# A change to a kernel

A Trainium2 kernel in raw Bass. Each change is traced through the code before it is run; then its result is given, and at the end why.

## The inputs

From the reference program:

~~~python
kernel_name = 'mk_adj_resnorm_d2_adj_r2_625ab3'
~~~

The reference program's inputs, by name, type and shape:

~~~text
x: float32 [8, 1024, 256]
adj: float32 [8, 1024, 1024]
L0_gnn_W1: float32 [512, 256]
L0_gnn_b1: float32 [512]
L0_gnn_gamma: float32 [512]
L0_gnn_beta: float32 [512]
L0_gnn_W2: float32 [256, 512]
L0_gnn_b2: float32 [256]
L1_gnn_W: float32 [256, 512]
~~~

## The kernel

This version passes the check below. Parts that the changes do not touch are left out, as marked.

~~~python
from contextlib import ExitStack
import concourse.bass as bass
from concourse import mybir
F32 = mybir.dt.float32
F32R = mybir.dt.float32r
BF16 = mybir.dt.bfloat16
ALU = mybir.AluOpType
ACT = mybir.ActivationFunctionType
P = 128
NORM_EPS = 1e-5
DEG_EPS = 1e-6
TINY = 1.1754944e-38
# ... lines 13 to 21 stand in the diff
    "VM": (5, 1, 3, 5, 1, 3, 5, 1),
    "L": (2, 3, 4, 5, 0, 1, 2, 3),
}
SPLIT = 4096.0
# ... lines 26 to 39 stand in the diff
    DH = W1.shape[0]
    NT = C // P
    ND = D // P
    NH = DH // P
    CH = 512
    NCH = C // CH
    assert NCH == 2 and NT == 8 and ND == 2 and NH == 4
    Q = 32
    NB = P // Q
    RB = C // NB
# ... lines 50 to 55 stand in the diff
    def add_set(name, part):
        tb = TRANSPOSE_BANKS[0 if name == "bW2" else len(set_of) % 2]
        set_of[name, part] = tb, sum(other == tb for other, _ in set_of.values())
# ... lines 59 to 72 left out
    turn = [0]
    def add_job(stage, tile):
        if stage in PRODUCT_BANKS:
            bank = PRODUCT_BANKS[stage][tile]
        else:
            bank = TRANSPOSE_BANKS[turn[0] % 2]
            turn[0] += 1
        bank_of[stage, tile] = bank
        nth[stage, tile] = fills[bank]
        fills[bank] += 1
    for e in range(NT):
# ... lines 84 to 98 stand in the diff
    for i in range(NT + 1):
        if i < NT:
            add_job("TX", i)
# ... lines 102 to 107 left out
    with ctx:
        at = [(nc.sbuf_base + 63) // 64 * 64]
        def place(name, shape, dt, offset=None):
            n = 4 if dt != BF16 else 2
            for d in shape[1:]:
                n *= d
            if offset is None:
                offset = at[0]
                at[0] += (n + 63) // 64 * 64
            return nc.alloc_sbuf_tensor_at(name, shape, dt, offset=offset), offset, offset + (n + 63) // 64 * 64
        raw, raw_at, _ = place("raw", [P, NT, C], F32)
        H, H_at, _ = place("H", [P, NT, C], F32R)
        adjT, _, _ = place("adjT", [P, NT, C], F32)
        HT, HT_at, _ = place("HT", [P, NT, C], F32R)
        x_hi, _, _ = place("x_hi", [P, NT, DP], F32R)
        x_lo, x_lo_at, _ = place("x_lo", [P, NT, D], F32R)
        m_hi, m_hi_at, _ = place("m_hi", [P, NT, D], F32R)
        m_lo, m_lo_at, _ = place("m_lo", [P, NT, D], F32R)
        x_in, _, _ = place("x_in", [P, NT, D], F32)
        xres, xres_at, _ = place("xres", [P, NT, D], F32)
        w_row, _, _ = place("w_row", [P, C], F32)
# ... lines 129 to 152 stand in the diff
        assert nxt <= x_lo_at + 4 * NT * D
        WL_cross = [x_hi[:, 2 * d:2 * d + 2, 0:D] for d in range(ND)]
        x1_high = [x_hi[:, 2 * ND + n, 0:D] for n in range(X1_SLOTS)]
        x1_low, _, nxt = place("x1_low", [P, X1_SLOTS, D], F32R, H_at + 4 * C * X1_IN_H)
        x1_cross, _, nxt = place("x1_cross", [P, X1_SLOTS, D], F32R, nxt)
        assert nxt <= H_at + 4 * C * NT and 2 * ND + X1_SLOTS <= NT
        W1n, _, nxt = place("W1n", [P, NH, D], F32, m_hi_at)
        W2n, _, nxt = place("W2n", [P, ND, DH], F32, nxt)
# ... lines 161 to 173 stand in the diff
        assert NT >= 2 * NH and at[0] <= nc.sbuf_usable_end, (at[0], nc.sbuf_usable_end)
        psum = ctx.enter_context(nc.psum_tensor("bank", [P, N_BANKS, 512], F32))
        banks = [psum[:, n, :] for n in range(N_BANKS)]
        def sem(name):
            return ctx.enter_context(nc.semaphore(name))
        bank_full = [sem(f"bank_full{n}") for n in range(N_BANKS)]
        bank_empty = [sem(f"bank_empty{n}") for n in range(N_BANKS)]
        raw_loaded = [sem(f"raw_loaded{n}") for n in range(NT // 2)]
        adjB_loaded = [sem(f"adjB_loaded{n}") for n in range(NT)]
        first_rows_loaded = [sem(f"first_rows_loaded{n}") for n in range(NT)]
        first_x_loaded = [sem(f"first_x_loaded{n}") for n in range(NT // 2)]
        adjT_ready, first_x_hi = (sem(n) for n in ("adjT_ready", "first_x_hi"))
        x_loaded, w_loaded, W2_loaded, W1_loaded, WL_loaded, gamma_loaded, beta_loaded, bias_loaded, table_loaded = (
# ... lines 187 to 192 stand in the diff
        q_hi_done, q_split, y_ones = (sem(n) for n in ("q_hi_done", "q_split", "y_ones"))
# ... lines 194 to 202 stand in the diff
            sem(n) for n in ("WL_high_done", "WL_scaled", "WL_low_done", "WL_cross_done"))
        x1_high_done, x1_scaled, x1_cross_done = (sem(n) for n in ("x1_high_done", "x1_scaled", "x1_cross_done"))
        shift_1_done, shift_o_done, mean_1_scaled, mean_o_scaled = (
            sem(n) for n in ("shift_1_done", "shift_o_done", "mean_1_scaled", "mean_o_scaled"))
        deg_done, rdeg_done, o_done, sum_done = (sem(n) for n in ("deg_done", "rdeg_done", "o_done", "sum_done"))
        norms = ("h", "1", "o")
        stats_done = sem("stats_done")
# ... lines 210 to 216 stand in the diff
            return banks[bank_of[stage, tile]]
        def full(stage, tile, b):
            n = bank_of[stage, tile]
            return bank_full[n], b * fills[n] + (setup_fills[n] + nth[stage, tile] + 1)
        def emptied(stage, tile, b):
            n = bank_of[stage, tile]
            return bank_empty[n], b * fills[n] + (setup_empties[n] + nth[stage, tile] + 1)
        def free(stage, tile, b):
            n = bank_of[stage, tile]
            return bank_empty[n], b * fills[n] + (setup_empties[n] + nth[stage, tile])
        def set_full(name, part):
            tb, turn = set_of[name, part]
            return bank_full[tb], turn + 1
        def set_empty(name, part):
            tb, turn = set_of[name, part]
            return bank_empty[tb], turn + 1
        def set_bank(name, part):
            return banks[set_of[name, part][0]]
        def fills_bank(ins, stage, tile):
            ins.then_inc(bank_full[bank_of[stage, tile]], 1)
        def empties_bank(ins, stage, tile):
            ins.then_inc(bank_empty[bank_of[stage, tile]], 1)
# ... lines 239 to 242 left out
        def store_run(queue, t, a):
            n = a * RB + t * Q
            queue.dma_start(out[B - 1, n:n + Q, :], xres[a * Q:(a + 1) * Q, t, :]).then_inc(out_stored, 16)
        block = ctx.enter_context(nc.Block())
        @block.sync
        def _(sp):
# ... lines 249 to 257 stand in the diff
                                     .rearrange("(t r) e -> r t e", r=Q)).then_inc(raw_loaded[j], 16)
            def load_first_rows(t):
                sp.dma_start(raw[:, t, :], adj[0, t * P:(t + 1) * P, :]).then_inc(first_rows_loaded[t], 16)
# ... lines 261 to 286 left out
            sp.dma_start(W1n[:, :, :], W1.rearrange("(t p) d -> p t d", p=P)).then_inc(W1_loaded, 16)
            load_first_rows(7)
# ... lines 289 to 299 stand in the diff
                    load_x(b + 1)
                    load_graph(b + 1)
                    for t in range(NT):
                        sp.wait_ge(H_ready, (b + 1) * NT + t + 1)
# ... lines 304 to 323 left out
            sp.wait_ge(out_stored, OUT_0 + OUT_B * (B - 2) + 16 * NB * (NT // 2 + 1))
        @block.gpsimd
        def _(pool):
            nc.gpsimd.memset(ident[:, :], 0.0).then_inc(ident_zero, 1)
# ... lines 328 to 333 stand in the diff
                                    base=0, pattern=[[-1, P]], channel_multiplier=1).then_inc(ident_ready, 1)
            def split_x(b):
                pool.wait_ge(x_hi_done, b)
# ... lines 337 to 346 stand in the diff
                add_b2(b)
            def add_b2(b):
# ... lines 349 to 352 left out
            def shift_of(norm, which, rstd, shift, scaled, done, i, b):
                pool.wait_ge(rstd_done[norm], b * NT + i + 1)
                nc.gpsimd.tensor_tensor(shift[:, i:i + 1], mv[:, which, i, 0:1], rstd[:, i:i + 1], ALU.mult)                  .then_inc(scaled, 1)
# ... lines 356 to 365 stand in the diff
                                            ALU.subtract).then_inc(q_split, 1)
                for d in range(ND):
# ... lines 368 to 395 left out
        @block.scalar
        def _(act):
# ... lines 398 to 403 stand in the diff
                act.wait_ge(x_loaded, b * IN_B)
                nc.scalar.activation(x_hi[:, :, 0:D], x_in[:, :, :], ACT.Copy).then_inc(x_hi_done, 1)
            def split_first_x_hi(j):
                act.wait_ge(first_x_loaded[j], 16)
                nc.scalar.activation(x_hi[:, 2 * j:2 * j + 2, 0:D], x_in[:, 2 * j:2 * j + 2, :], ACT.Copy)\
                  .then_inc(first_x_hi, 1)
            def take_weight(name, part, target):
                act.wait_ge(*set_full(name, part))
                nc.scalar.activation(target, set_bank(name, part)[:, :], ACT.Copy)\
                  .then_inc(bank_empty[set_of[name, part][0]], 1)
            def scale_W2(part):
# ... lines 415 to 423 stand in the diff
                act.wait_ge(rBe_ready, b * NT + (e + 1 if stage == "S1" else NT))
                nc.scalar.activation(m_hi[:, e, :], bank(stage, e)[:, 0:D], ACT.Identity, scale=rBe[:, e:e + 1])\
                  .then_inc(m_hi_done, 1)
            def root(norm, which, std, i, b):
                act.wait_ge(var_done[norm], b * NT + i + 1)
                nc.scalar.activation(std[:, i:i + 1], mv[:, which, i, 1:2], ACT.Sqrt, bias=eps_c)\
                  .then_inc(std_done[norm], 1)
# ... lines 431 to 435 left out
            def take_set(name, part):
                if name == "W1":
                    take_weight("W1", part, W1T[:, part, :])
                elif name == "WL":
                    take_weight("WL", part, WLT[:, part, :])
                elif name == "W2":
# ... lines 442 to 448 stand in the diff
                take_adjT(c, 0)
                if c in BETWEEN:
# ... lines 451 to 456 left out
                if c == NT - 2:
                    for d in range(ND):
                        act.wait_ge(*set_empty("W1", d))
                        nc.scalar.activation(W1_high[:, d, :], W1T[:, d, :], ACT.Copy, scale=ROUND_DOWN)\
                          .then_inc(W1_high_done, 1)
            for e in range(NT):
# ... lines 463 to 513 stand in the diff
                for d in range(ND):
                    nc.scalar.activation(WL_high[:, d, :], WLT[:, d, :], ACT.Copy, scale=ROUND_DOWN)\
                      .then_inc(WL_high_done, 1)
                for d in range(ND):
                    nc.scalar.activation(WL_cross[d], WLT[:, d, :].rearrange("p (a c) -> p a c", a=2), ACT.Copy,
                                         scale=ROUND_DOWN / SPLIT).then_inc(WL_scaled, 1)
                def centre_rows(norm, rstd, shift, done, i):
                    act.wait_ge(done, b * NT + i + 1)
                    nc.scalar.activation(xres[:, i, :], xres[:, i, :], ACT.Identity,
                                         scale=rstd[:, i:i + 1], bias=shift[:, i:i + 1]).then_inc(normed[norm], 1)
# ... lines 524 to 530 left out
                for i in range(NT):
                    root("1", 1, std_1, i, b)
                    if i > 0:
                        centre_rows("1", rstd_1, shift_1, shift_1_done, i - 1)
# ... lines 535 to 540 stand in the diff
                        centre_rows("1", rstd_1, shift_1, shift_1_done, NT - 1)
                    act.wait_ge(*full("V", i, b))
                    empties_bank(nc.scalar.activation(yv[:, i, 0:2 * D], bank("V", i)[:, :], ACT.Copy,
                                                      scale=1.0 + 1.0 / SPLIT), "V", i)
# ... lines 545 to 550 stand in the diff
                        for a in range(NB // 2, NB):
                            store_run(act, NT - 2, a)
                    root("o", 2, std_o, i, b)
# ... lines 554 to 566 left out
        def _(dve):
# ... lines 568 to 575 left out
            def sum_Dn(c, b, into, loaded):
# ... lines 577 to 581 left out
                nc.vector.scalar_tensor_tensor(out=into[:, :], in0=raw[:, c, :], scalar=0.0, in1=w_row[:, :],
                                               op0=ALU.not_equal, op1=ALU.mult,
                                               accum_out=dn[:, c:c + 1]).then_inc(dn_ready, 1)
            def build_rDn(b):
# ... lines 586 to 598 stand in the diff
            def centre(norm, which, rows, rstd, i, b):
                dve.wait_ge(rstd_done[norm], b * NT + i + 1)
                nc.vector.tensor_scalar(rows, rows, mv[:, which, i, 0:1], rstd[:, i:i + 1],
                                        ALU.subtract, ALU.mult).then_inc(normed[norm], 1)
            def moments(norm, which, src, i, b):
                nc.vector.bn_stats(stats[:, i, :], src)
                dve.drain()
                nc.vector.bn_aggr(mv[:, which, i, :], stats[:, i, :]).then_inc(var_done[norm], 1)
# ... lines 607 to 688 left out
            for e in range(N_SIDE, NT):
                take_rBe(e, 0)
                sum_Dn(4 + e - N_SIDE, 0, unread, (first_rows_loaded[4 + e - N_SIDE], 16))
                take_m_lo("S1", e, 0, e)
            for t in range(4 + NT - N_SIDE, NT):
# ... lines 694 to 761 stand in the diff
                    take_m_lo("S3", e, b, NT + e)
                next_Dn((NT - 1,), unread)
# ... lines 764 to 839 left out
        def _(pe):
            mm = nc.tensor.matmul
            pe.wait_ge(ident_ready, 1)
            def transpose_four(name, part, four):
                tb, turn = set_of[name, part]
                if turn > 0:
                    pe.wait_ge(bank_empty[tb], turn)
                for j, src in enumerate(four):
                    last = nc.tensor.transpose(banks[tb][:, j * P:(j + 1) * P], src, ident[:, :])
                last.then_inc(bank_full[tb], 1)
# ... lines 850 to 873 left out
            def s1_step(e, c, b):
# ... lines 875 to 877 left out
                for n, args in enumerate((hi, lo) if c < NT - 1 else (lo, hi)):
                    last = mm(*args, start=(c == 0 and n == 0), stop=(c == NT - 1 and n == 1))
# ... lines 880 to 883 left out
            def transpose_set(name, part):
# ... lines 885 to 891 left out
                elif name == "W2":
                    pe.wait_ge(W2_loaded, 16)
# ... lines 894 to 907 stand in the diff
                transpose_adj(c, 0)
# ... lines 909 to 922 left out
            for e in range(N_SIDE, NT):
                pe.wait_ge(*free("S1", e, 0))
                for c in range(NT):
# ... lines 926 to 932 stand in the diff
                        job = ch * ND + d
                        if k == 0:
                            pe.wait_ge(*free("S2", job, b))
                        for n, m in enumerate((m_hi, m_lo)):
                            last = mm(bank("S2", job)[:, :], m[:, k, d * P:(d + 1) * P],
                                      HT[:, k, ch * CH:(ch + 1) * CH], start=(k == 0 and n == 0),
                                      stop=(k == NT - 1 and n == 1))
                        if k == NT - 1:
                            fills_bank(last, "S2", job)
                for k in range(NT):
                    pe.wait_ge(HT_ready, b * NT + max(NT // NCH, k + 1))
# ... lines 944 to 993 stand in the diff
                    for d in range(ND):
                        last = nc.tensor.transpose(bank("TX", i)[:, d * P:(d + 1) * P],
# ... lines 996 to 1036 left out
def kernel(**inputs):
# ... lines 1038 to 1043 left out
    for name in _INS:
        a = _np.ascontiguousarray(inputs[name])
        arrays[f"in_{name}_dram"] = a
        args.append(nc.dram_tensor(f"in_{name}_dram", a.shape, _mybir.dt.from_np(a.dtype), kind="ExternalInput").ap())
    shape = inputs['x'].shape
    args.append(nc.dram_tensor("out_0_dram", shape, _mybir.dt.from_np(_np.dtype('float32')),
# ... lines 1050 to 1053 left out
~~~

## The check

Each version is built for the chip and then run in the instruction-level simulator with its race detector on. The run must end, and the outputs must be finite and agree with the reference within bounds. A version can fail by a data race, a semaphore race, a deadlock, NaN or inf, wrong values, a read of memory that it has not written, or a refusal by the build. The simulator fills memory that was never written with NaN and refuses most reads of bytes that still belong to an earlier tile.

## Change 1, to the kernel above

~~~diff
--- before.py
+++ after.py
@@ -13,9 +13,9 @@
 PRODUCT_BANKS = {
     "S1": (0, 1, 2, 3, 4, 5, 7, 6),
     "S2": (2, 3, 4, 5),
-    "P": (0, 1, 0, 1, 0, 1, 0, 1),
-    "M": (2, 3, 2, 3, 2, 3, 2, 3),
-    "Q": (4, 5, 4, 5, 4, 5, 4, 5),
+    "P": (0, 6, 2, 0, 6, 4, 2, 0),
+    "M": (1, 7, 3, 1, 7, 5, 3, 1),
+    "Q": (6, 7, 4, 5, 6, 7, 4, 5),
     "S3": (0, 1, 2, 3, 4, 5, 0, 1),
     "S4": (2, 3, 4, 5, 0, 1, 2, 3),
     "V": (4, 0, 2, 4, 0, 2, 4, 0),
@@ -26,14 +26,13 @@
 ROUND_DOWN = 1.0 - 0.5 / SPLIT
 TRANSPOSE_BANKS = (6, 7)
 N_BANKS = 8
-SECOND_CHUNK = {0: (0, 1, 2, 3), 1: (4, 5), 2: (6, 7)}
-LAG_T = 2
-LAG_Q = 3
-H_SLOTS = 3
+Q_FIRST = 5
+T_SLOTS = 3
 FIRST_DN_AT = (4, 6)
 X1_SLOTS = 3
 H_EARLY = 5
 X1_IN_H = 6
+DN_IN_Q = {5: (0,), 6: (1,)}
 DN_BEFORE = {4: (4,), 5: (5,), 7: (6,)}
 def graph_net(nc, x, adj, W1, b1, gamma, beta, W2, b2, WL, out):
     B, C, D = x.shape
@@ -50,6 +49,8 @@
     assert RB == Q * NT
     DP = D + 2
     YP = 2 * D + 1
+    NJ = NCH * NH
+    NSQ = NCH * (NH - 1)
     BETWEEN = {1: ("gamma",), NT - 3: ("W1", "W1"), NT - 2: ("W2", "W2"), NT - 1: ("WL", "WL")}
     N_SIDE = TRANSPOSE_BANKS[0]
     set_of = {}
@@ -84,15 +85,11 @@
         add_job("S1", e)
     for j in range(NCH * ND):
         add_job("S2", j)
-    for s in range(NT + LAG_Q):
-        if s < NT:
-            add_job("M", s)
-            add_job("P", s)
-        if 0 <= s - LAG_Q < NT - 1:
-            add_job("Q", s - LAG_Q)
-        if 0 <= s - LAG_T < NT:
-            add_job("TH", s - LAG_T)
-    add_job("Q", NT - 1)
+    for j in range(NJ):
+        add_job("P", j)
+        add_job("M", j)
+    for i in range(NT):
+        add_job("Q", i)
     for stage in ("S3", "S4"):
         for e in range(NT):
             add_job(stage, e)
@@ -129,24 +126,27 @@
         W1_high, _, _ = place("W1_high", [P, ND, DH], F32R)
         W1_low, _, _ = place("W1_low", [P, ND, DH], F32R)
         W1_cross, _, _ = place("W1_cross", [P, ND, DH], F32R)
-        gW2T, _, _ = place("gW2T", [P, NH, D], F32)
+        gW2T, _, _ = place("gW2T", [P, NH, D + 1], F32)
         WLT, _, _ = place("WLT", [P, ND, 2 * D], F32)
-        b1_row, _, _ = place("b1_row", [P, DH], F32)
+        ssum_0, _, _ = place("ssum_0", [P, CH], F32)
         b2_row, _, _ = place("b2_row", [P, D], F32)
         bW2_row, _, _ = place("bW2_row", [P, D], F32)
         q_f32, q_at, _ = place("q_f32", [P, 2, D], F32)
         ident, _, _ = place("ident", [P, P], F32)
         small, _, _ = place("small", [P, 24, NT], F32)
         z_high, _, nxt = place("z_high", [P, ND, C], F32R, raw_at)
+        z_f32, _, _ = place("z_f32", [P, ND, C], F32, nxt)
         z_low, _, nxt = place("z_low", [P, ND, C], F32R, nxt)
         z_cross, _, nxt = place("z_cross", [P, ND, C], F32R, nxt)
-        hrow, _, nxt = place("hrow", [P, H_SLOTS, DH], F32, nxt)
-        xnT, _, nxt = place("xnT", [P, NH, P], F32, nxt)
+        hpre, hpre_at, nxt = place("hpre", [P, T_SLOTS, CH], F32, nxt)
+        ssum_1, _, nxt = place("ssum_1", [P, CH], F32, nxt)
+        ssum = (ssum_0, ssum_1)
+        hT, _, _ = place("hT", [P, NH, C], F32, m_hi_at)
         assert nxt <= raw_at + 4 * NT * C
         adjB, _, _ = place("adjB", [P, NT, NB, RB], F32, raw_at)
         yv, _, nxt = place("yv", [P, NT, YP], F32, HT_at)
         o_f32, _, nxt = place("o_f32", [P, 2, D], F32, nxt)
-        unread_Q, _, _ = place("unread_Q", [P, C], BF16, m_lo_at + 4 * D * (NT - 2))
+        unread_Q, _, _ = place("unread_Q", [P, C], BF16, hpre_at + 4 * CH * (T_SLOTS - 1))
         unread, _, _ = place("unread", [P, C], BF16, q_at)
         WL_high, _, nxt = place("WL_high", [P, ND, 2 * D], F32R, x_lo_at)
         WL_low, _, nxt = place("WL_low", [P, ND, 2 * D], F32R, nxt)
@@ -161,13 +161,16 @@
         WLn, _, nxt = place("WLn", [P, ND, 2 * D], F32, nxt)
         beta_row, _, nxt = place("beta_row", [P, DH], F32, nxt)
         bW2_wide, _, nxt = place("bW2_wide", [P, ND, P], F32, nxt)
-        gamma_n, _, _ = place("gamma_n", [P, P], F32, nxt)
+        gamma_n, _, nxt = place("gamma_n", [P, P], F32, nxt)
+        mean_n, _, nxt = place("mean_n", [P, P], F32, nxt)
+        assert nxt <= m_lo_at + 4 * NT * D and m_lo_at == m_hi_at + 4 * NT * D
+        W2_mean = ssum_0[:, 0:D]
         W1T, _, _ = place("W1T", [P, ND, DH], F32, xres_at)
         def col(n):
             return small[:, n, :]
         (dn, dn_pos, dn_safe, dn_inv, rDn, be_safe, rBe, deg_safe, rdeg, std_h, rstd_h, std_1, rstd_1,
-         std_o, rstd_o, gb, rDn_main, rDn_cross, shift_h, shift_1, shift_o) = (col(n) for n in (*range(16), *range(18, 23)))
-        gamma_c, bW2_c, eps_c = gb[:, 0:NH], gb[:, NH:NH + ND], small[:, 16, 0:1]
+         std_o, rstd_o, gb, shift_1, shift_o) = (col(n) for n in (*range(16), 18, 19))
+        gamma_c, b1_c, bW2_c, eps_c = gb[:, 0:NH], gb[:, NH:2 * NH], small[:, 20, 0:ND], small[:, 16, 0:1]
         zero_c = small[:, 23, 0:1]
         stats, _, _ = place("stats", [P, NT, 6], F32)
         mv, _, _ = place("mv", [P, 3, NT, 2], F32)
@@ -187,6 +190,8 @@
             sem(n) for n in ("x_loaded", "w_loaded", "W2_loaded", "W1_loaded", "WL_loaded",
                               "gamma_loaded", "beta_loaded", "bias_loaded",
                               "table_loaded"))
+        row_stored, row_loaded = sem("row_stored"), sem("row_loaded")
+        rDn_dram = nc.dram_tensor("rDn_row", [C], F32)
         ident_zero, ident_ready, zero_ready, eps_ready, ones_ready, x_split, x_hi_done, xb_part, xb_ready = (
             sem(n) for n in ("ident_zero", "ident_ready", "zero_ready", "eps_ready", "ones_ready", "x_split", "x_hi_done",
                              "xb_part", "xb_ready"))
@@ -194,9 +199,12 @@
         H_ready, HT_ready, dn_ready, rDn_part, rDn_ready = (
             sem(n) for n in ("H_ready", "HT_ready", "dn_ready", "rDn_part", "rDn_ready"))
         be_done, rBe_ready, m_hi_done = (sem(n) for n in ("be_done", "rBe_ready", "m_hi_done"))
-        relu_done = sem("relu_done")
-        z_high_done, z_high_scaled, z_cross_done, shift_done = (
-            sem(n) for n in ("z_high_done", "z_high_scaled", "z_cross_done", "shift_done"))
+        relu_done, squared, squares_summed, msq_done = (
+            sem(n) for n in ("relu_done", "squared", "squares_summed", "msq_done"))
+        mean_ready, unit_ready, W2_mean_done, W2_centred = (
+            sem(n) for n in ("mean_ready", "unit_ready", "W2_mean_done", "W2_centred"))
+        z_high_done, z_high_scaled, z_low_done, z_cross_done = (
+            sem(n) for n in ("z_high_done", "z_high_scaled", "z_low_done", "z_cross_done"))
         W1_high_done, W1_low_done, W1_cross_done = (
             sem(n) for n in ("W1_high_done", "W1_low_done", "W1_cross_done"))
         WL_high_done, WL_scaled, WL_low_done, WL_cross_done = (
@@ -210,7 +218,7 @@
         var_done = {n: sem(f"var_done_{n}") for n in norms}
         std_done = {n: sem(f"std_done_{n}") for n in norms}
         rstd_done = {n: sem(f"rstd_done_{n}") for n in norms}
-        normed = {n: sem(f"normed_{n}") for n in norms}
+        normed = {n: sem(f"normed_{n}") for n in ("1", "o")}
         W2T_scaled, bW2_summed, bW2_wide_done = sem("W2T_scaled"), sem("bW2_summed"), sem("bW2_wide_done")
         out_stored = sem("out_stored")
         def bank(stage, tile):
@@ -249,9 +257,10 @@
             def load_graph(b):
                 for j in range(NT // 2):
                     if j == 0:
-                        sp.wait_ge(*full("P", NT - 1, b - 1))
+                        sp.wait_ge(*full("M", NJ - 1, b - 1))
                     elif j == NT // 2 - 1:
                         sp.wait_ge(*full("Q", NT - 1, b - 1))
+                        sp.wait_ge(dn_ready, b * NT + len(DN_IN_Q))
                     for a in range(NB):
                         sp.dma_start(raw[a * Q:(a + 1) * Q, 2 * j:2 * j + 2, :],
                                      adj[b, a * RB + 2 * j * Q:a * RB + (2 * j + 2) * Q, :]
@@ -289,11 +298,10 @@
             sp.dma_start(W2n[:, :, :], W2.rearrange("(t p) d -> p t d", p=P)).then_inc(W2_loaded, 16)
             sp.dma_start(beta_row[:, :], beta.partition_broadcast(P)).then_inc(beta_loaded, 16)
             sp.dma_start(WLn[:, :, :], WL.rearrange("(t p) d -> p t d", p=P)).then_inc(WL_loaded, 16)
-            sp.dma_start(b1_row[:, :], b1.partition_broadcast(P)).then_inc(bias_loaded, 16)
             sp.dma_start(b2_row[:, :], b2.partition_broadcast(P)).then_inc(bias_loaded, 16)
             def graph(b, more, first):
                 if more:
-                    sp.wait_ge(dn_ready, b * NT + NT)
+                    sp.wait_ge(*emptied("S2", NCH * ND - 1, b))
                     load_w(b + 1)
                     sp.wait_ge(xb_ready, b * NT + NT)
                     sp.wait_ge(x_split, b * NT + NT)
@@ -328,6 +336,8 @@
             nc.gpsimd.memset(x_hi[:, :, D:DP].bitcast(F32), 1.0).then_inc(ones_ready, 1)
             nc.gpsimd.memset(eps_c, NORM_EPS).then_inc(eps_ready, 1)
             nc.gpsimd.memset(zero_c, 0.0).then_inc(zero_ready, 1)
+            nc.gpsimd.memset(mean_n[:, :], 1.0 / DH).then_inc(mean_ready, 1)
+            nc.gpsimd.memset(gW2T[:, :, D:D + 1], 1.0 / DH).then_inc(unit_ready, 1)
             pool.wait_ge(zero_ready, 1)
             pool.wait_ge(ident_zero, 1)
             nc.gpsimd.affine_select(out=ident[:, :], in_=ident[:, :], compare_op=ALU.not_equal, fill=1.0,
@@ -337,10 +347,11 @@
                 for t in range(NT):
                     nc.gpsimd.tensor_tensor(x_lo[:, t, :], x_in[:, t, :], x_hi[:, t, 0:D].bitcast(F32), ALU.subtract)\
                       .then_inc(x_split, 1)
-            for j in range(NT // 2):
-                pool.wait_ge(first_x_loaded[j], 16)
-            pool.wait_ge(bias_loaded, 16 * 2)
-            pool.wait_ge(z_cross_done, ND)
+            pool.wait_ge(W2_mean_done, 1)
+            for k in range(NH):
+                nc.gpsimd.tensor_tensor(gW2T[:, k, 0:D], gW2T[:, k, 0:D], W2_mean, ALU.subtract).then_inc(W2_centred, 1)
+            pool.wait_ge(bias_loaded, 16)
+            pool.wait_ge(rDn_ready, 1)
             def residual(b):
                 for t in range(NT):
                     nc.gpsimd.tensor_tensor(xres[:, t, :], x_in[:, t, :], x_in[:, t, :], ALU.add).then_inc(xb_part, 1)
@@ -356,10 +367,19 @@
                 pool.wait_ge(scaled, b * NT + i + 1)
                 nc.gpsimd.tensor_tensor(shift[:, i:i + 1], zero_c, shift[:, i:i + 1], ALU.subtract).then_inc(done, 1)
             def graph(b, more):
-                for d in range(ND):
-                    pool.wait_ge(*emptied("S2", ND + d, b))
-                    nc.gpsimd.tensor_tensor(z_cross[:, d, CH:2 * CH], z_high[:, d, CH:2 * CH].bitcast(F32),
-                                            z_low[:, d, CH:2 * CH].bitcast(F32), ALU.subtract).then_inc(z_cross_done, 1)
+                for ch in range(NCH):
+                    cols = slice(ch * CH, (ch + 1) * CH)
+                    for d in range(ND):
+                        pool.wait_ge(z_low_done, b * (NCH * ND) + ch * ND + d + 1)
+                        nc.gpsimd.tensor_tensor(z_cross[:, d, cols], z_high[:, d, cols].bitcast(F32),
+                                                z_low[:, d, cols].bitcast(F32), ALU.subtract).then_inc(z_cross_done, 1)
+                for j in range(NJ):
+                    if j % NH > 0:
+                        pool.wait_ge(squared, b * NJ + j + 1)
+                        if j % NH > 1:
+                            pool.wait_ge(squares_summed, b * NSQ + j // NH * (NH - 1) + j % NH - 1)
+                        nc.gpsimd.tensor_tensor(ssum[j // NH][:, :], ssum[j // NH][:, :], hpre[:, j % T_SLOTS, :], ALU.add)\
+                          .then_inc(squares_summed, 1)
                 for i in range(NT):
                     pool.wait_ge(q_hi_done, b * NT + i + 1)
                     nc.gpsimd.tensor_tensor(x_lo[:, i, :], q_f32[:, i % 2, :], x_hi[:, i, 0:D].bitcast(F32),
@@ -398,6 +418,7 @@
             act.dma_start(x_in[:, 0:2, :], x[0, 0:2 * P, :].rearrange("(t p) d -> p t d", p=P))\
                .then_inc(first_x_loaded[0], 16)
             act.dma_start(gamma_n[0:NH, :], gamma.rearrange("(k p) -> k p", p=P)).then_inc(gamma_loaded, 16)
+            act.dma_start(gamma_n[NH:2 * NH, :], b1.rearrange("(k p) -> k p", p=P)).then_inc(gamma_loaded, 16)
             act.wait_ge(eps_ready, 1)
             nc.scalar.activation(small[:, 17, 0:1], eps_c, ACT.Sqrt).then_inc(table_loaded, 1)
             def split_x_hi(b):
@@ -415,9 +436,9 @@
                 act.wait_ge(*set_empty("gamma", 0))
                 act.wait_ge(*set_full("W2", part))
                 k = 2 * part
-                nc.scalar.activation(gW2T[:, k, :], set_bank("W2", part)[:, 0:D], ACT.Copy,
+                nc.scalar.activation(gW2T[:, k, 0:D], set_bank("W2", part)[:, 0:D], ACT.Copy,
                                      scale=gamma_c[:, k:k + 1]).then_inc(W2T_scaled, 1)
-                nc.scalar.activation(gW2T[:, k + 1, :], set_bank("W2", part)[:, D:2 * D], ACT.Copy,
+                nc.scalar.activation(gW2T[:, k + 1, 0:D], set_bank("W2", part)[:, D:2 * D], ACT.Copy,
                                      scale=gamma_c[:, k + 1:k + 2]).then_inc(bank_empty[set_of["W2", part][0]], 1)
             def take_m_hi(stage, e, b, n):
                 act.wait_ge(*full(stage, e, b))
@@ -442,7 +463,7 @@
                     scale_W2(part)
                 else:
                     act.wait_ge(*set_full("gamma", 0))
-                    nc.scalar.activation(gamma_c, set_bank("gamma", 0)[:, 0:NH], ACT.Copy)\
+                    nc.scalar.activation(gb, set_bank("gamma", 0)[:, 0:2 * NH], ACT.Copy)\
                       .then_inc(bank_empty[set_of["gamma", 0][0]], 1)
             split_first_x_hi(0)
             for c in range(NT):
@@ -463,51 +484,63 @@
                 take_m_hi("S1", e, 0, e)
                 if e == 0:
                     act.wait_ge(*set_full("bW2", 0))
+                    nc.scalar.activation(W2_mean, set_bank("bW2", 0)[:, D:2 * D], ACT.Copy).then_inc(W2_mean_done, 1)
                     nc.scalar.activation(bW2_row[:, :], set_bank("bW2", 0)[:, 0:D], ACT.Copy)\
                       .then_inc(bank_empty[set_of["bW2", 0][0]], 1)
             act.wait_ge(W1_low_done, ND)
             nc.scalar.activation(xres[:, :, :], x_in[:, :, :], ACT.Copy, scale=2.0).then_inc(xb_part, NT)
+            def store_rDn(b):
+                act.wait_ge(rDn_ready, b + 1)
+                act.wait_ge(row_loaded, b * 16)
+                act.dma_start(rDn_dram.rearrange("(t p) -> p t", p=P), rDn, allow_slow_non_contiguous=True).then_inc(row_stored, 16)
+            def load_rDn_row(b):
+                act.wait_ge(row_stored, b * 16 + 16)
+                act.dma_start(w_row[:, :], rDn_dram[:].partition_broadcast(P)).then_inc(row_loaded, 16)
+            act.wait_ge(rDn_ready, 1)
+            act.dma_start(rDn_dram.rearrange("(t p) -> p t", p=P), rDn, allow_slow_non_contiguous=True).then_inc(row_stored, 16)
+            load_rDn_row(0)
             def graph(b, more):
                 def take_z_high(ch, d):
                     cols = slice(ch * CH, (ch + 1) * CH)
-                    act.wait_ge(*full("S2", ch * ND + d, b))
-                    nc.scalar.activation(z_high[:, d, cols], bank("S2", ch * ND + d)[:, :], ACT.Copy,
+                    act.wait_ge(*emptied("S2", ch * ND + d, b))
+                    nc.scalar.activation(z_high[:, d, cols], z_f32[:, d, cols], ACT.Copy,
                                          scale=ROUND_DOWN).then_inc(z_high_done, 1)
-                    nc.scalar.activation(z_cross[:, d, cols], bank("S2", ch * ND + d)[:, :], ACT.Copy,
+                    nc.scalar.activation(z_cross[:, d, cols], z_f32[:, d, cols], ACT.Copy,
                                          scale=SPLIT * ROUND_DOWN).then_inc(z_high_scaled, 1)
-                def centre_h(i):
-                    act.wait_ge(shift_done, b * NT + i + 1)
-                    nc.scalar.activation(hrow[:, i % H_SLOTS, :], hrow[:, i % H_SLOTS, :], ACT.Identity,
-                                         scale=rstd_h[:, i:i + 1], bias=shift_h[:, i:i + 1])\
-                      .then_inc(normed["h"], 1)
+                def add_b1(j):
+                    act.wait_ge(*full("P", j, b))
+                    if j >= T_SLOTS and (j - T_SLOTS) % NH > 0:
+                        act.wait_ge(squares_summed, b * NSQ + (j - T_SLOTS) // NH * (NH - 1) + (j - T_SLOTS) % NH)
+                    elif j >= T_SLOTS:
+                        act.wait_ge(relu_done, b * NJ + j - T_SLOTS + 1)
+                    empties_bank(nc.scalar.activation(hpre[:, j % T_SLOTS, :], bank("P", j)[:, :], ACT.Identity,
+                                                      scale=1.0 + 1.0 / SPLIT, bias=b1_c[:, j % NH:j % NH + 1]), "P", j)
+                def take_relu(j):
+                    act.wait_ge(*emptied("M", j, b))
+                    nc.scalar.activation(hT[:, j % NH, j // NH * CH:(j // NH + 1) * CH], hpre[:, j % T_SLOTS, :], ACT.Relu)\
+                      .then_inc(relu_done, 1)
+                def square_mean(i):
+                    act.wait_ge(*full("Q", i, b))
+                    nc.scalar.activation(mv[:, 0, i, 0:1], bank("Q", i)[:, D:D + 1], ACT.Square).then_inc(msq_done, 1)
                 def take_x_hi(i):
                     act.wait_ge(*emptied("Q", i, b))
                     nc.scalar.activation(x_hi[:, i, 0:D], q_f32[:, i % 2, :], ACT.Copy).then_inc(q_hi_done, 1)
                 act.wait_ge(HT_ready, b * NT + NT)
                 act.wait_ge(dn_ready, b * NT + NT)
-                take_z_high(0, 0)
-                take_z_high(0, 1)
-                for s in range(NT + LAG_Q):
-                    if s == max(SECOND_CHUNK):
-                        take_z_high(1, 0)
-                    if 0 <= s - 1 < NT:
-                        root("h", 0, std_h, s - 1, b)
-                    if s == max(SECOND_CHUNK):
-                        take_z_high(1, 1)
-                    if s == 1:
-                        centre_h(0)
-                    if 0 <= s - LAG_T < NT:
-                        act.wait_ge(*full("TH", s - LAG_T, b))
-                        empties_bank(nc.scalar.activation(xnT[:, :, :].rearrange("p k c -> p (k c)"),
-                                                          bank("TH", s - LAG_T)[:, :], ACT.Copy), "TH", s - LAG_T)
-                    if s < NT:
-                        act.wait_ge(*emptied("P", s, b))
-                        nc.scalar.activation(hrow[:, s % H_SLOTS, :], hrow[:, s % H_SLOTS, :], ACT.Relu)\
-                          .then_inc(relu_done, 1)
-                    if 1 <= s - 1 < NT:
-                        centre_h(s - 1)
-                    if s > LAG_Q:
-                        take_x_hi(s - LAG_Q - 1)
+                for d in range(ND):
+                    take_z_high(0, d)
+                for d in range(ND):
+                    take_z_high(1, d)
+                    add_b1(d)
+                for j in range(NJ):
+                    take_relu(j)
+                    if j + ND < NJ:
+                        add_b1(j + ND)
+                for i in range(NT):
+                    square_mean(i)
+                    if i > 0:
+                        take_x_hi(i - 1)
+                    root("h", 0, std_h, i, b)
                 take_x_hi(NT - 1)
                 for e in range(NT):
                     take_m_hi("S3", e, b, NT + e)
@@ -535,6 +568,8 @@
                     if NT - 4 <= i < NT - 1:
                         take_x1(i - (NT - 4))
                 for i in range(NT):
+                    if more and i == NT - 3:
+                        store_rDn(b + 1)
                     if i + 3 < NT:
                         take_x1(i + 3)
                     if i == 1:
@@ -545,6 +580,7 @@
                 if more:
                     act.wait_ge(*full("VM", NT - 1, b))
                     split_x_hi(b + 1)
+                    load_rDn_row(b + 1)
                 for i in range(NT):
                     if not more and i == NT - 1:
                         act.wait_ge(normed["o"], (B - 1) * NT + NT - 1)
@@ -586,13 +622,10 @@
                 dve.wait_ge(dn_ready, b * NT + NT)
                 nc.vector.tensor_scalar(dn_pos, dn, 0.0, None, ALU.is_gt).then_inc(rDn_part, 1)
                 nc.vector.tensor_scalar(dn_safe, dn, TINY, None, ALU.max).then_inc(rDn_part, 1)
-                dve.wait_ge(rDn_part, b * 4 + 2)
+                dve.wait_ge(rDn_part, b * 3 + 2)
                 nc.vector.reciprocal(dn_inv, dn_safe).then_inc(rDn_part, 1)
-                dve.wait_ge(rDn_part, b * 4 + 3)
-                nc.vector.tensor_tensor(rDn, dn_inv, dn_pos, ALU.mult).then_inc(rDn_part, 1)
-                dve.wait_ge(rDn_part, b * 4 + 4)
-                nc.vector.tensor_scalar(rDn_main, rDn, 1.0 + 1.0 / SPLIT, None, ALU.mult).then_inc(rDn_ready, 1)
-                nc.vector.tensor_scalar(rDn_cross, rDn, -1.0 / SPLIT, None, ALU.mult).then_inc(rDn_ready, 1)
+                dve.wait_ge(rDn_part, b * 3 + 3)
+                nc.vector.tensor_tensor(rDn, dn_inv, dn_pos, ALU.mult).then_inc(rDn_ready, 1)
             def inverse_root(norm, std, rstd, i, b):
                 dve.wait_ge(std_done[norm], b * NT + i + 1)
                 nc.vector.reciprocal(rstd[:, i:i + 1], std[:, i:i + 1]).then_inc(rstd_done[norm], 1)
@@ -694,68 +727,70 @@
                 sum_Dn(t, 0, unread, (first_rows_loaded[t], 16))
             build_rDn(0)
             def graph(b, more):
-                dve.wait_ge(bias_loaded, 16 * 2)
-                dve.wait_ge(rDn_ready, b * 2 + 2)
+                dve.wait_ge(rDn_ready, b + 1)
+                def scale_z(ch, d):
+                    cols = slice(ch * CH, (ch + 1) * CH)
+                    dve.wait_ge(*full("S2", ch * ND + d, b))
+                    dve.wait_ge(row_loaded, b * 16 + 16)
+                    empties_bank(nc.vector.tensor_tensor(z_f32[:, d, cols], bank("S2", ch * ND + d)[:, :],
+                                                         w_row[:, cols], ALU.mult), "S2", ch * ND + d)
                 def take_z_low(ch, d):
                     cols = slice(ch * CH, (ch + 1) * CH)
                     dve.wait_ge(z_high_scaled, b * (NCH * ND) + ch * ND + d + 1)
+                    nc.vector.scalar_tensor_tensor(
+                        out=z_low[:, d, cols], in0=z_f32[:, d, cols], scalar=SPLIT,
+                        in1=z_cross[:, d, cols].bitcast(F32), op0=ALU.mult, op1=ALU.subtract).then_inc(z_low_done, 1)
+                def subtract_cross(j):
+                    dve.wait_ge(*full("M", j, b))
+                    dve.wait_ge(*emptied("P", j, b))
                     empties_bank(nc.vector.scalar_tensor_tensor(
-                        out=z_low[:, d, cols], in0=bank("S2", ch * ND + d)[:, :], scalar=SPLIT,
-                        in1=z_cross[:, d, cols].bitcast(F32), op0=ALU.mult, op1=ALU.subtract), "S2", ch * ND + d)
+                        out=hpre[:, j % T_SLOTS, :], in0=bank("M", j)[:, :], scalar=-1.0 / SPLIT,
+                        in1=hpre[:, j % T_SLOTS, :], op0=ALU.mult, op1=ALU.add), "M", j)
+                def square(j):
+                    f, ch = j % NH, j // NH
+                    h = hT[:, f, ch * CH:(ch + 1) * CH]
+                    dve.wait_ge(relu_done, b * NJ + j + 1)
+                    if j == 0:
+                        dve.wait_ge(W2_centred, NH)
+                    nc.vector.tensor_tensor(hpre[:, j % T_SLOTS, :] if f > 0 else ssum[ch][:, :], h, h, ALU.mult)\
+                      .then_inc(squared, 1)
                 def take_q(i):
-                    dve.wait_ge(*full("Q", i, b))
+                    dve.wait_ge(msq_done, b * NT + i + 1)
+                    nc.vector.scalar_tensor_tensor(out=mv[:, 0, i, 1:2], in0=bank("Q", i)[:, D + 1:D + 2],
+                                                   scalar=mv[:, 0, i, 0:1], in1=mv[:, 0, i, 0:1],
+                                                   op0=ALU.max, op1=ALU.subtract).then_inc(var_done["h"], 1)
+                    inverse_root("h", std_h, rstd_h, i, b)
+                    dve.wait_ge(rstd_done["h"], b * NT + i + 1)
                     if i >= 2:
                         dve.wait_ge(q_split, b * NT + i - 1)
-                    empties_bank(nc.vector.tensor_tensor(q_f32[:, i % 2, :], bank("Q", i)[:, 0:D],
-                                                         bW2_row[:, :], ALU.add), "Q", i)
+                    empties_bank(nc.vector.scalar_tensor_tensor(
+                        out=q_f32[:, i % 2, :], in0=bank("Q", i)[:, 0:D], scalar=rstd_h[:, i:i + 1],
+                        in1=bW2_row[:, :], op0=ALU.mult, op1=ALU.add), "Q", i)
+                for d in range(ND):
+                    scale_z(0, d)
                 for d in range(ND):
                     take_z_low(0, d)
-                    dve.wait_ge(*emptied("S2", d, b))
-                    nc.vector.tensor_tensor(z_cross[:, d, 0:CH], z_high[:, d, 0:CH].bitcast(F32),
-                                            z_low[:, d, 0:CH].bitcast(F32), ALU.subtract).then_inc(z_cross_done, 1)
-                def moments_h(i):
-                    dve.wait_ge(relu_done, b * NT + i + 1)
-                    moments("h", 0, hrow[:, i % H_SLOTS, :], i, b)
-                def shift_of(i):
-                    inverse_root("h", std_h, rstd_h, i, b)
-                    dve.wait_ge(rstd_done["h"], b * NT + i + 1)
-                    nc.vector.tensor_scalar(shift_h[:, i:i + 1], mv[:, 0, i, 0:1], rstd_h[:, i:i + 1], -1.0,
-                                            ALU.mult, ALU.mult).then_inc(shift_done, 1)
-                for s in range(NT + LAG_Q):
-                    if s in (1, 2):
-                        moments_h(s - 1)
-                    if s < NT:
-                        dve.wait_ge(*full("M", s, b))
-                        empties_bank(nc.vector.scalar_tensor_tensor(
-                            out=hrow[:, s % H_SLOTS, :], in0=bank("M", s)[:, :], scalar=rDn_cross[:, s:s + 1],
-                            in1=b1_row[:, :], op0=ALU.mult, op1=ALU.add), "M", s)
-                    if 2 < s <= NT:
-                        moments_h(s - 1)
-                    if s == 1:
-                        shift_of(0)
-                    if s == max(SECOND_CHUNK):
-                        take_z_low(1, 0)
-                    if s < NT:
-                        dve.wait_ge(*full("P", s, b))
-                        dve.wait_ge(*emptied("M", s, b))
-                        empties_bank(nc.vector.scalar_tensor_tensor(
-                            out=hrow[:, s % H_SLOTS, :], in0=bank("P", s)[:, :], scalar=rDn_main[:, s:s + 1],
-                            in1=hrow[:, s % H_SLOTS, :], op0=ALU.mult, op1=ALU.add), "P", s)
-                    if 1 < s <= NT:
-                        shift_of(s - 1)
-                    if s == max(SECOND_CHUNK):
-                        take_z_low(1, 1)
-                    if s > LAG_Q:
-                        take_q(s - LAG_Q - 1)
+                for d in range(ND):
+                    scale_z(1, d)
+                for d in range(ND):
+                    take_z_low(1, d)
+                    subtract_cross(d)
+                for j in range(NJ):
+                    square(j)
+                    if j + ND < NJ:
+                        subtract_cross(j + ND)
                 def next_Dn(tiles, into):
                     if more:
                         for c in tiles:
                             sum_Dn(c, b + 1, into, (raw_loaded[c // 2], (b + 1) * IN_B))
-                next_Dn((0,), unread_Q)
-                take_q(NT - 1)
-                next_Dn((1, 2, 3), unread_Q)
+                if more:
+                    dve.wait_ge(squares_summed, b * NSQ + NSQ)
+                for i in range(NT):
+                    take_q(i)
+                    next_Dn(DN_IN_Q.get(i, ()), unread_Q)
                 if more:
                     dve.wait_ge(q_split, b * NT + NT)
+                next_Dn((2, 3), unread)
                 for e in range(NT):
                     if e in DN_BEFORE:
                         next_Dn(DN_BEFORE[e], unread)
@@ -894,14 +929,24 @@
                     transpose_four("W2", part, [W2n[:, o, k * P:(k + 1) * P]
                                                 for k in (2 * part, 2 * part + 1) for o in range(ND)])
                 elif name == "gamma":
-                    pe.wait_ge(gamma_loaded, 16)
+                    pe.wait_ge(gamma_loaded, 32)
                     tb, turn = set_of["gamma", 0]
                     pe.wait_ge(bank_empty[tb], turn)
-                    nc.tensor.transpose(banks[tb][:, 0:NH], gamma_n[0:NH, :], ident[0:NH, 0:NH])\
+                    nc.tensor.transpose(banks[tb][:, 0:2 * NH], gamma_n[0:2 * NH, :], ident[0:2 * NH, 0:2 * NH])\
                       .then_inc(bank_full[tb], 1)
                 else:
                     pe.wait_ge(bW2_wide_done, ND)
-                    transpose_four("bW2", 0, [bW2_wide[:, o, :] for o in range(ND)])
+                    pe.wait_ge(mean_ready, 1)
+                    for part in range(NH // 2):
+                        pe.wait_ge(*set_empty("W2", part))
+                    pe.wait_ge(W2T_scaled, NH // 2)
+                    tb, turn = set_of["bW2", 0]
+                    pe.wait_ge(bank_empty[tb], turn)
+                    for k in range(NH):
+                        mm(banks[tb][:, D:2 * D], mean_n[:, :], gW2T[:, k, 0:D], start=(k == 0), stop=(k == NH - 1))
+                    for o in range(ND):
+                        last = nc.tensor.transpose(banks[tb][:, o * P:(o + 1) * P], bW2_wide[:, o, :], ident[:, :])
+                    last.then_inc(bank_full[tb], 1)
             pe.wait_ge(ones_ready, 1)
             for c in range(NT):
                 pe.wait_ge(first_rows_loaded[c], 16)
@@ -926,7 +971,6 @@
                     if e == N_SIDE and c == NT - 3:
                         transpose_set("bW2", 0)
                     s1_step(e, c, 0)
-            pe.wait_ge(W2T_scaled, NH // 2)
             def graph(b, more):
                 def s2_step(ch, k):
                     for d in range(ND):
@@ -944,50 +988,46 @@
                     pe.wait_ge(*emptied("S1", k, b))
                     s2_step(0, k)
                 pe.wait_ge(HT_ready, b * NT + NT)
+                for k in range(NT):
+                    s2_step(1, k)
+                for j in range(NJ):
+                    ch, f = j // NH, j % NH
+                    nodes, feats = slice(ch * CH, (ch + 1) * CH), slice(f * P, (f + 1) * P)
+                    if j == 0:
+                        pe.wait_ge(W1_cross_done, ND)
+                    pe.wait_ge(*free("P", j, b))
+                    if f == 0:
+                        pe.wait_ge(z_low_done, b * (NCH * ND) + (ch + 1) * ND)
+                    for d in range(ND):
+                        mm(bank("P", j)[:, :], W1_high[:, d, feats], z_high[:, d, nodes], start=(d == 0), stop=False)
+                        last = mm(bank("P", j)[:, :], W1_low[:, d, feats], z_low[:, d, nodes],
+                                  start=False, stop=(d == ND - 1))
+                    fills_bank(last, "P", j)
+                    pe.wait_ge(*free("M", j, b))
+                    if f == 0:
+                        pe.wait_ge(z_cross_done, b * (NCH * ND) + (ch + 1) * ND)
+                    for d in range(ND):
+                        last = mm(bank("M", j)[:, :], W1_cross[:, d, feats], z_cross[:, d, nodes],
+                                  start=(d == 0), stop=(d == ND - 1))
+                    fills_bank(last, "M", j)
                 def take_product_Q(i):
+                    ch, n = i // (NT // NCH), i % (NT // NCH)
                     pe.wait_ge(*free("Q", i, b))
-                    pe.wait_ge(*emptied("TH", i, b))
+                    pe.wait_ge(relu_done, b * NJ + (ch + 1) * NH)
+                    if i == 0:
+                        pe.wait_ge(unit_ready, 1)
+                        pe.wait_ge(W2_centred, NH)
                     for k in range(NH):
-                        last = mm(bank("Q", i)[:, 0:D], xnT[:, k, :], gW2T[:, k, :],
-                                  start=(k == 0), stop=(k == NH - 1))
-                    fills_bank(last, "Q", i)
-                def transpose_hidden(i):
-                    pe.wait_ge(*free("TH", i, b))
-                    pe.wait_ge(normed["h"], b * NT + i + 1)
-                    for k in range(NH):
-                        last = nc.tensor.transpose(bank("TH", i)[:, k * P:(k + 1) * P],
-                                                   hrow[:, i % H_SLOTS, k * P:(k + 1) * P], ident[:, :])
-                    fills_bank(last, "TH", i)
+                        mm(bank("Q", i)[:, 0:D + 1], hT[:, k, i * P:(i + 1) * P], gW2T[:, k, :],
+                           start=(k == 0), stop=(k == NH - 1))
+                    pe.wait_ge(squares_summed, b * NSQ + (ch + 1) * (NH - 1))
+                    fills_bank(mm(bank("Q", i)[:, D + 1:D + 2], ssum[ch][:, n * P:(n + 1) * P], gW2T[:, 0, D:D + 1],
+                                  start=True, stop=True), "Q", i)
+                for i in range(Q_FIRST):
+                    take_product_Q(i)
                 def last_of_Q(c):
-                    i = NT - LAG_Q + c
-                    if i < NT:
-                        take_product_Q(i)
-                    if i + 1 < NT:
-                        transpose_hidden(i + 1)
-                for s in range(NT):
-                    for k in SECOND_CHUNK.get(s, ()):
-                        s2_step(1, k)
-                    if s < NT:
-                        pe.wait_ge(*free("M", s, b))
-                        if s == 0:
-                            pe.wait_ge(W1_cross_done, ND)
-                        if s % (CH // P) == 0:
-                            pe.wait_ge(z_cross_done, b * (NCH * ND) + (s // (CH // P) + 1) * ND)
-                        nodes = slice(s * P, (s + 1) * P)
-                        for d in range(ND):
-                            last = mm(bank("M", s)[:, :], z_cross[:, d, nodes], W1_cross[:, d, :],
-                                      start=(d == 0), stop=(d == ND - 1))
-                        fills_bank(last, "M", s)
-                        pe.wait_ge(*free("P", s, b))
-                        for d in range(ND):
-                            mm(bank("P", s)[:, :], z_high[:, d, nodes], W1_high[:, d, :], start=(d == 0), stop=False)
-                            last = mm(bank("P", s)[:, :], z_low[:, d, nodes], W1_low[:, d, :],
-                                      start=False, stop=(d == ND - 1))
-                        fills_bank(last, "P", s)
-                    if s >= LAG_Q:
-                        take_product_Q(s - LAG_Q)
-                    if s >= LAG_T:
-                        transpose_hidden(s - LAG_T)
+                    if Q_FIRST + c < NT:
+                        take_product_Q(Q_FIRST + c)
                 def transpose_x1(i):
                     pe.wait_ge(*free("TX", i, b))
                     pe.wait_ge(normed["1"], b * NT + i + 1)
~~~

### Trace

1. Inventory, in diff order.
 - Bank tables: new P, M and Q banks. LAG_*, SECOND_CHUNK and H_SLOTS go; Q_FIRST=5, T_SLOTS=3 and DN_IN_Q arrive. NJ=8, NSQ=6.
 - Jobs: P/M by (chunk, feature block), Q by tile; TH is gone.
 - Space: gW2T gains a column, ssum_0 replaces b1_row; z_f32 over z_low, hpre, ssum_1 in raw, hT over m_hi/m_lo, mean_n, W2_mean, unread_Q moved. `small` is renumbered, and row/mean/square semaphores and DRAM `rDn_row` are added.
 - SP: load_graph and load_w waits change, b1_row load goes. Pool: memsets, W2 centring, z_cross, square sums. ACT: b1 load, gb, W2_mean, rDn store and row load, new hidden stage. DVE: rDn_ready once per graph, scale_z, subtract_cross, square, take_q. PE: gamma/b1 transpose, W2 mean, P/M/Q products.

2. Raw overlay in bytes. z_high 0..8192, z_f32/z_low 8192..16384, z_cross ..24576, hpre 3·2048 ..30720, ssum_1 ..32768. The limit 4·8·1024 = 32768 is met exactly. Overlay of W1n: 3·4096 + 2048 + 1024 + 512 + 512 = 16384, equal to m_hi plus m_lo. hT is 4·4096 = 16384, also exact.

3. Total space. Four big arrays 131072; x_hi 8256, x_lo 8192, m 16384, x_in 8192, xres 8192, w_row 4096 gives 184384. W1 splits 12288, gW2T 4112 padded to 4160, WLT 4096, ssum_0 2048, rows 2048, q_f32 2048, ident 512, small 768, stats 192, mv 192 gives 212736. The Trainium skill's SBUF page puts usable space near 208 KiB = 212992. Growth is 64 bytes; `sbuf_base` and `sbuf_usable_end` are not printed, so a small risk stays open.

4. Columns: 16 plus 18, 19 is 18 columns for 18 names. gb holds gamma in 0:4 and b1 in 4:8; bW2_c is at 20, eps 16, zero 23. No overlap. gamma_n rows 0:8 come from two DMAs on one semaphore, and PE waits 32, the full sum.

5. Does the W2 mean read complete data? PE waits mean_ready, both `set_empty("W2", part)` and W2T_scaled 2, so all four k are scaled. mean_n (1/512) times gW2T, summed over k, gives the column mean on every partition in columns 256:512. The two transposes then write 0:256; they may clear written bits but no data, and the sum is finished. ACT took W2 before its e=0 wait on bW2, so there is no cycle. mean_n lies in m_lo tile 7; S1 tile 7 follows bW2 on PE. Pool centres only after W2_mean_done. ssum_0 is first overwritten by square(0), held by `dve.wait_ge(W2_centred, NH)`.

6. rDn row. The store writes node t·128+p from rDn[p,t]; z column t·128+p belongs to tile t, partition p, the same pairing as the removed rDn_main[:, s]. `load_rDn_row` waits row_stored 16(b+1); the store waits row_loaded 16b, so the DRAM bytes are not overwritten while read. rDn_ready follows every dn, hence every shown sum_Dn read of w_row. load_w(b+1) waits the last S2 emptied, the last scale_z on DVE. Rewriting rDn comes after row_loaded was met. The position of build_rDn(b+1) against ACT's wait at i=5 is in omitted DVE lines.

7. z stage. DVE scale_z(0,0) fills z_f32 after S2 full (all HT_ready) and row_loaded. ACT reads z_f32 twice; z_high_scaled comes second, then take_z_low writes the same bytes elementwise in place. Pool replaces z_cross after z_low_done. PE waits z_low_done 2 then 4 and z_cross_done 2 then 4. Products reassemble as (1+1/S)P + b1 − M/S, as before with rDn folded into z.

8. Order of the three engines. ACT: high(0,0), high(0,1), high(1,0), add_b1(0), high(1,1), add_b1(1). DVE: scale and low of chunk 0, scale chunk 1, low(1,0), sub(0), low(1,1), sub(1). sub(0) needs M0, which needs z_cross_done 2 only; Pool has that. low(1,1) needs scaled 4, which ACT reaches after add_b1(0), needing P0 only. No cycle.

9. hpre slots. add_b1(3) reuses slot 0 after relu 1; square(0) goes to ssum_0. add_b1(4) waits squares_summed 1, j=5 waits 2, j=6 waits 3, j=7 waits relu_done 5. Pool j=1 waits squared 2; j=2 summed 1; j=5 squared 6; j=6 summed 3+0+1=4; j=7 waits 5. All counts match their producers. Could add_b1(5) starve square(2)? DVE reaches square(2) after sub(3), whose P3 was emptied two trips before. It proceeds.

10. Banks. Bank 0: S1, P0, P3, P7, S3; bank 6: S1 7, P1, P4, Q0, Q4; bank 7: S1 6, M1, M4, Q1, Q5; banks 4 and 5: S2, P5/M5, Q2/Q3, Q6/Q7. The add_job order equals PE order within each bank. Removing eight TH jobs leaves the TX turn parity unchanged. Any remaining TH reference would be in omitted lines.

11. Q stage. The bank holds 257 columns, then column 257 from ssum; the second start clears bits only. ACT squares the mean and signals; DVE reads afterwards, so the two engines do not meet in the bank. max(E, μ²)−μ² is the variance, and centred weights make h·W equal the centred product. ACT trip i: square, x_hi(i−1), root(i); DVE q(i−1) needs root(i−1) only. DVE q(i) needs q_split i−1, whose x_hi was made at ACT trip i−1. No deadlock.

12. hT over m: relu(0) waits M0 emptied, after all S2 reads. m_hi of S3 is written after full S3, which needs every x tile and thus Q7.

13. Reload. j=0 waits M7; z_high, z_low and z_cross readers are finished by then. unread_Q is hpre slot 2; DVE waits all squares summed first. The j=3 load waits Q7 and dn_ready (b+1)·8+2, met at DVE i=6 from raw_loaded[0], loaded before that wait. In the reload, `unread` over q_f32 is used only after q_split NT.

14. Weighing. Every printed count and alias closes. The riskiest new access is the reload over hpre and ssum_1, closed by `sp.wait_ge(dn_ready, b * NT + len(DN_IN_Q))` with the Q7 wait. What remains is unseen: the space end and where build_rDn(b+1) stands. The forecast is a pass.

Verdict before the run: it passes the check (chance of passing: 77 in 100).

### Result

The version passed the check. It also gave the right result on a Trainium2 chip.

## Why change 1 passed

A near version failed with a data race:

~~~text
RaceCondition: Single-core race (core 0)
READ(ssum_0_65) without proper synchronization with prior op WRITE(ssum_0_65) which is Pool instruction #29, but this READ is only synchronized with Pool instructions through #26.
Prior Instruction I-682 :  PL TensorTensor wait:S[squared]>=R[Pool_tmp_679] out=[dt.float32@ssum_0_65_set:[[512, 128], [1, 512]]] in=[dt.float32@ssum_0_65_set:[[512, 128], [1, 512]], dt.float32@hpre_75_set+512:[[1536, 128], [1, 512]]] op=AluOpType.add  update:S[squares_summed]++1
[cut]
~~~

From that version to this one:

~~~diff
--- before.py
+++ after.py
@@ -377,4 +377,6 @@
                     if j % NH > 0:
                         pool.wait_ge(squared, b * NJ + j + 1)
+                        if j % NH > 1:
+                            pool.wait_ge(squares_summed, b * NSQ + j // NH * (NH - 1) + j % NH - 1)
                         nc.gpsimd.tensor_tensor(ssum[j // NH][:, :], ssum[j // NH][:, :], hpre[:, j % T_SLOTS, :], ALU.add)\
                           .then_inc(squares_summed, 1)
~~~

The easiest place to break is the running sum on Pool. Each add reads and rewrites the same `ssum[j // NH]`, and `squared` says only that DVE wrote the new square. The line that orders the adds is `pool.wait_ge(squares_summed, b * NSQ + j // NH * (NH - 1) + j % NH - 1)`. With b = 0 it asks for 1 and 2 at j = 2 and 3, and for 4 and 5 at j = 6 and 7. Each is exactly the increment of the preceding add. At j = 1 and 5 the earlier value comes from DVE, and the `squared` wait covers it.

The near version differs only by that guarded wait. Its message names I-682, a Pool add that waits on `squared`, writes `ssum_0_65` and reads `hpre_75_set+512`. That is slot 1, so j = 1. The unsynchronised reader is cut from the message. After that write `ssum_0` is next read by the Pool add at j = 2, and the only reader outside Pool, the Q product on PE, waits on `squares_summed` in both versions; the reader is therefore that Pool add. `squared` reaching 3 does not imply the first sum: `square(2)` depends on relu 2, not on `squares_summed`.

The deciding rule comes from the message: a read must be synchronised with the prior Pool write, and Pool program order did not count as that. The near version on a chip: not run.

The trace in hindsight. The forecast was right. Step 9 decided it: its values for `squares_summed` (1, 4 and 5 at j = 2, 6 and 7) match the code. It treated them as counts that agree and did not say that the Pool-to-Pool read of `ssum` needs them; step 14 put the main risk in the raw reload instead. The space total recounts to 212736 with 64 bytes of growth. The pass settles the doubt of step 3 about `sbuf_usable_end`, and those of steps 6 and 10 about the left-out DVE lines and any leftover TH use. Step 10's claim that job order equals PE order within each bank rested on the left-out calls of `last_of_Q`. Step 5's order of the W2 takes also rested partly on left-out lines.

To carry over. When a change adds an in-place accumulation on Pool, check that each add after the first is ordered behind the previous add by a wait that covers it or an explicit drain, since a wait on the producer of the new operand does not by itself order it behind that add.
